# A change to a kernel

A Trainium2 kernel in Tile for eight cores. Each change is traced through the code before it is run; then its result is given, and at the end why.

## The inputs

From the reference program:

~~~python
kernel_name = 'mk_decoder_postln_d1_seqx_r8_cc8c5e'
~~~

The reference program's inputs, by name, type and shape, before any split over the cores:

~~~text
x: bfloat16 [32, 64, 256]
ctx_2048: bfloat16 [32, 64, 256]
L0_attn_w_project: bfloat16 [768, 256]
L0_attn_w_out: bfloat16 [256, 256]
L0_xattn_Wq: bfloat16 [64, 64]
L0_xattn_bq: bfloat16 [64]
L0_xattn_Wk: bfloat16 [64, 64]
L0_xattn_bk: bfloat16 [64]
L0_xattn_Wv: bfloat16 [64, 64]
L0_xattn_bv: bfloat16 [64]
L0_xattn_Wo: bfloat16 [64, 64]
L0_xattn_bo: bfloat16 [64]
L0_ffn_w1: bfloat16 [1024, 256]
L0_ffn_b1: bfloat16 [1024]
L0_ffn_ln_g: bfloat16 [1024]
L0_ffn_ln_b: bfloat16 [1024]
L0_ffn_w2: bfloat16 [256, 1024]
L0_ffn_b2: bfloat16 [256]
~~~

## The kernel

This version passes the check below.

~~~python
import math
import numpy as np
import ml_dtypes
import concourse.bass as bass
import concourse.tile as tile
from concourse import mybir
F32 = mybir.dt.float32
BF = mybir.dt.bfloat16
F16 = mybir.dt.float16
ACT = mybir.ActivationFunctionType
ALU = mybir.AluOpType
AX = mybir.AxisListType
EPS = 1e-5
MAGIC = 1536.0
WMAGIC = 192.0
SH = ("core_a", "core_b", "hbm")
def input_shard_spec():
    return {"x": (SH, None, None), "ctx_2048": (SH, None, None)}
def _consts():
    a = np.zeros((128, 192), np.float32)
    a[:, 0:128] = np.eye(128)
    k = np.arange(128) % 64
    a[:, 128:192] = np.where(k[:, None] > np.arange(64)[None, :], -1e9, 0.0)
    c = np.zeros((128, 512), np.float32)
    kc = 8
    inv = 1.0 / 10000.0 ** (np.arange(0, kc, 2, dtype=np.float32) / kc)
    f = np.arange(256, dtype=np.float32)[:, None] * inv[None, :].astype(np.float32)
    pos = np.concatenate([f, f], axis=-1)
    cos, sin = np.cos(pos).T, np.sin(pos).T
    c[:, 0:256] = np.tile(np.concatenate([cos, sin, cos, sin]), (4, 1))
    c[:, 256:512] = np.tile(np.concatenate([cos, cos, sin, sin]), (4, 1))
    R = np.zeros((8, 8), np.float32)
    for i in range(4):
        R[i, i + 4] = -1.0
        R[i + 4, i] = 1.0
    I8 = np.eye(8, dtype=np.float32)
    e = np.zeros((64, 640), np.float32)
    for h in range(8):
        for blk, (mq, mk) in enumerate([(I8, I8), (R, I8), (I8, R), (R, R)]):
            e[8 * h:8 * h + 8, 32 * h + 8 * blk:32 * h + 8 * blk + 8] = mq.T
            e[8 * h:8 * h + 8, 256 + 32 * h + 8 * blk:256 + 32 * h + 8 * blk + 8] = mk.T
    e[:, 512:576] = np.eye(64)
    e[:, 576:640] = np.eye(64)
    return [v.astype(ml_dtypes.bfloat16) for v in (a, c, e)]
def _constf():
    c = np.zeros((128, 4), np.float32)
    par = (np.arange(128) // 16) % 2
    c[:, 0] = par == 0
    c[:, 1] = par == 1
    c[:, 2] = -0.5
    return c
FLOOR = 1e-5 * math.sqrt(EPS)
def kernel(tc, ins, outs):
    nc = tc.nc
    out = outs[0][:, :, :]
    ins = {k: v[tuple(slice(None) for _ in v.shape)] for k, v in ins.items()}
    V, S, G, PE = nc.vector, nc.scalar, nc.gpsimd, nc.tensor
    ca, cc_, ce = _consts()
    ca_d = nc.inline_tensor(ca, name="kconst_a")
    cc_d = nc.inline_tensor(cc_, name="kconst_c")
    ce_d = nc.inline_tensor(ce, name="kconst_e")
    cf_d = nc.inline_tensor(_constf(), name="kconst_f")
    with tc.sbuf_pool(name="wp", bufs=1) as wp, \
         tc.sbuf_pool(name="work", bufs=2) as wk:
        def sb(name, shape, dt=BF):
            return wp.tile(shape, dt, name=name)
        ring = [0]
        def psS(dt=F32, n=1024, k=None):
            if k is None:
                k = ring[0] % 3
                ring[0] += 1
            return pools[0].tile([128, n], dt, name="psS%d" % k, tag="S%d" % k, bufs=1)
        def psm(shape, dt=F32, tag="M"):
            return pools[0].tile(shape, dt, name="ps" + tag, tag=tag, bufs=1)
        pools = [None]
        xs = sb("xs", [128, 2, 256])
        wpj = sb("wpj", [128, 6, 256])
        wou = sb("wou", [128, 2, 256])
        ca = sb("ca", [128, 192])
        ct = sb("ct", [128, 512])
        ce = sb("ce", [64, 640])
        cf = sb("cf", [128, 4], F32)
        cx = sb("cx", [128, 2, 256])
        wq = sb("wq", [64, 4, 64])
        bi = sb("bi", [64, 4])
        w1 = sb("w1", [128, 8, 256])
        w2 = sb("w2", [128, 2, 1024])
        b1z = sb("b1z", [128, 1024])
        lg = sb("lg", [128, 1024])
        lb = sb("lb", [128, 1024])
        b2 = sb("b2", [128, 256])
        SP = nc.sync
        wpv = ins["L0_attn_w_project"].rearrange("(c p) d -> p c d", p=128)
        SP.dma_start(out=ca[:], in_=ca_d[:, :])
        S.dma_start(out=wpj[:, 0:4], in_=wpv[:, 0:4])
        SP.dma_start(out=xs[:], in_=ins["x"].flatten_outer_dims().rearrange("(p q) d -> q p d", q=128))
        S.dma_start(out=wpj[:, 4:6], in_=wpv[:, 4:6])
        nc.scalar.preload_act_table_set("natural_log_exp_and_others")
        SP.dma_start(out=cf[:], in_=cf_d[:, :])
        SP.dma_start(out=ce[:], in_=ce_d[:, :])
        SP.dma_start(out=wou[:], in_=ins["L0_attn_w_out"].rearrange("(c p) d -> p c d", p=128))
        SP.dma_start(out=cx[:], in_=ins["ctx_2048"].flatten_outer_dims().rearrange("(p q) d -> q p d", q=128))
        SP.dma_start(out=ct[:], in_=cc_d[:, :])
        SP.dma_start(out=w1[:], in_=ins["L0_ffn_w1"].rearrange("(c p) d -> p c d", p=128))
        SP.dma_start(out=w2[:], in_=ins["L0_ffn_w2"].rearrange("(c p) d -> p c d", p=128))
        for i, n in ((1, "Wk"), (0, "Wq"), (2, "Wv"), (3, "Wo")):
            G.dma_start(out=wq[:, i, :], in_=ins["L0_xattn_" + n])
        with nc.allow_non_contiguous_dma(reason="bias columns"):
            for i, n in ((1, "bk"), (0, "bq"), (2, "bv"), (3, "bo")):
                G.dma_start(out=bi[:, i:i + 1], in_=ins["L0_xattn_" + n].unsqueeze(1))
        ident, maskn = ca[:, 0:128], ca[:, 128:192]
        trq, trk = ct[:, 0:256], ct[:, 256:512]
        eqk = [ce[:, 0:256], ce[:, 256:512]]
        dup64 = ce[:, 512:640]
        mh = cf[:, 2:3]
        vab = sb("vab", [128, 2, 2, 16, 17])
        wxT = sb("wxT", [128, 2, 2, 256])
        wbd = sb("wbd", [128, 2, 128])
        dz = [sb("dz%d" % p, [128, 128]) for p in range(2)]
        vpad = [sb("vpad%d" % p, [128, 2, 2, 1024]) for p in range(2)]
        onesf = sb("onesf", [128, 128], F32)
        wrm = sb("wrm", [128, 512])
        V.memset(wrm[:], 0.0)
        V.memset(vab[:], 0.0)
        for p in range(2):
            V.memset(vab[0:64, p, 0, :, 16:17], 1.0)
            V.memset(vab[64:128, p, 1, :, 16:17], 1.0)
        V.memset(wxT[:], 0.0)
        V.memset(wbd[:], 0.0)
        def vdiag(p, sc, bb, off):
            t = vpad[p][:, sc, bb, :]
            return bass.AP(t.tensor, t.offset + off, [list(t.ap[0]), [136, 8], [1, 8]])
        def vpad_init(p):
            G.memset(vpad[p][:].bitcast(F32), 0.0)
            for sc in range(2):
                for bb in range(2):
                    G.memset(vdiag(p, sc, bb, 64 * (1 - bb)), 1.0)
        vpad_init(0)
        vpad_init(1)
        G.memset(b1z[:].bitcast(F32), 0.0)
        G.memset(onesf[:], 1.0)
        for p in range(2):
            G.memset(dz[p][:], 0.0)
        SP.dma_start(out=b1z[0:1, :], in_=ins["L0_ffn_b1"].unsqueeze(0))
        SP.dma_start(out=lg[:], in_=ins["L0_ffn_ln_g"].partition_broadcast(128))
        SP.dma_start(out=lb[:], in_=ins["L0_ffn_ln_b"].partition_broadcast(128))
        SP.dma_start(out=b2[:], in_=ins["L0_ffn_b2"].partition_broadcast(128))
        xT = [sb("xT%d" % p, [128, 2, 128]) for p in range(2)]
        wpT = sb("wpT", [128, 2, 768])
        woT = sb("woT", [128, 2, 256])
        qT = [[sb("qT%d%d" % (p, e), [128, 2, 128]) for e in range(2)] for p in range(2)]
        kT = [sb("kT%d" % p, [128, 2, 128]) for p in range(2)]
        PT = [sb("PT%d" % p, [128, 4, 4, 64]) for p in range(2)]
        rcs = sb("rcs", [128, 2, 16, 1], F32)
        x1 = [sb("x1_%d" % p, [128, 256]) for p in range(2)]
        sts = {}
        def masks(p):
            sts[p] = [psm([128, 256], tag="B%d" % j) for j in range(4)]
            for j in range(4):
                PE.matmul(sts[p][j][:].rearrange("k (a q) -> k a q", a=4), ident,
                          maskn.unsqueeze(1).to_broadcast([128, 4, 64]), start=True, stop=False, skip_group_check=True)
        def trans4(dst, src):
            for dh in range(2):
                for c in range(2):
                    PE.transpose(dst[:, dh, c * 128:(c + 1) * 128], src[:, c, dh * 128:(dh + 1) * 128], ident)
        def x_trans(p, dst):
            for dh in range(2):
                PE.transpose(dst[:, dh, :], xs[:, p, dh * 128:(dh + 1) * 128], ident)
            V.tensor_copy(xT[p][:], dst)
        def proj(p, o_, b0):
            for c in range(2):
                for dh in range(2):
                    PE.matmul(o_[:, c, :], wpT[:, dh, b0 + c * 128:b0 + (c + 1) * 128], xT[p][:, dh, :], start=dh == 0, stop=dh == 1)
        def proj_v(p, o_):
            for dh in range(2):
                PE.matmul(o_, xT[p][:, dh, :], wpT[:, dh, 512:768], start=dh == 0, stop=dh == 1)
            cp = V.tensor_copy if p == 0 else S.copy
            cp(vab[0:64, p, 0, :, 0:16], o_[0:64].rearrange("q (h c) -> q h c", c=16))
            cp(vab[64:128, p, 1, :, 0:16], o_[64:128].rearrange("q (h c) -> q h c", c=16))
        def scores(p):
            for c in range(2):
                for par in range(2):
                    for bb in range(2):
                        for j in range(4):
                            o = (c * 2 + par) * 64
                            PE.matmul(sts[p][j][64 * bb:64 * bb + 64, o:o + 64],
                                      kT[p][32 * j:32 * j + 32, c, 64 * bb:64 * bb + 64],
                                      qT[p][par][32 * j:32 * j + 32, c, 64 * bb:64 * bb + 64],
                                      start=False, stop=True, skip_group_check=True)
            for j in range(4):
                S.activation(PT[p][:, j].rearrange("k a q -> k (a q)"), sts[p][j][:], ACT.Exp, scale=0.25)
        def layernorm(o, s, nm):
            st6 = wk.tile([128, 6], F32, name=nm + "_st")
            mv = wk.tile([128, 2], F32, name=nm + "_mv")
            ve = wk.tile([128, 1], F32, name=nm + "_ve")
            rs = wk.tile([128, 1], F32, name=nm + "_rs")
            V.bn_stats(st6[:], s)
            V.bn_aggr(mv[:], st6[:])
            V.tensor_scalar(ve[:], mv[:, 1:2], EPS, None, ALU.add)
            G.tensor_tensor(rs[:], ve[:], mh, ALU.pow)
            yield
            V.tensor_scalar(o, s, mv[:, 0:1], rs[:], ALU.subtract, ALU.mult)
            return mv, rs
        def self_tail(p, tags="MMM"):
            o = psm([128, 16, 17], tag=tags[0])
            for h in range(16):
                c, j, par = h // 8, (h % 8) // 2, h % 2
                for bb in range(2):
                    PE.matmul(o[64 * bb:64 * bb + 64, h], PT[p][:, j, c * 2 + par, :], vab[:, p, bb, h], start=True, stop=True)
            yield
            att = wk.tile([128, 16, 16], BF, name="att")
            V.reciprocal(rcs[:, p], o[:, :, 16:17])
            V.tensor_tensor(att[:], o[:, :, 0:16], rcs[:, p].to_broadcast([128, 16, 16]), ALU.mult)
            yield
            af = att[:].rearrange("q h c -> q (h c)")
            t = psm([128, 2, 128], BF, tag=tags[1])
            for dh in range(2):
                PE.transpose(t[:, dh, :], af[:, dh * 128:(dh + 1) * 128], ident)
            aT = wk.tile([128, 2, 128], BF, name="aT")
            V.tensor_copy(aT[:], t[:])
            yield
            t = psm([128, 256], tag=tags[2])
            for dh in range(2):
                PE.matmul(t[:], aT[:, dh, :], woT[:, dh, :], start=dh == 0, stop=dh == 1)
            s1 = wk.tile([128, 256], F32, name="s1")
            V.tensor_tensor(s1[:], t[:], xs[:, p, :], ALU.add)
            yield from layernorm(x1[p][:], s1[:], "ln1")
        bx = sb("bx", [128, 5], F32)
        bvd = sb("bvd", [128, 1])
        KS = [[sb("KS%d%d" % (p, g), [128, 2, 256]) for g in range(2)] for p in range(2)]
        QS = [[sb("QS%d%d" % (p, g), [128, 2, 256]) for g in range(2)] for p in range(2)]
        def cross_wx(i, t):
            for half in range(2):
                PE.matmul(t[64 * half:64 * half + 64, :], wq[:, i, :], eqk[i], start=True, stop=True)
            S.copy(wxT[0:64, i, 0, :], t[0:64, :])
            S.copy(wxT[64:128, i, 1, :], t[64:128, :])
        def cross_wbd(t):
            for i in range(2):
                for half in range(2):
                    PE.matmul(t[64 * half:64 * half + 64, i, :], wq[:, 2 + i, :], ident[0:64, 0:64], start=True, stop=True)
            S.copy(wbd[0:64, :, 0:64], t[0:64])
            S.copy(wbd[64:128, :, 64:128], t[64:128])
        def cross_bias(t):
            for i in range(2):
                for g in range(2):
                    PE.matmul(t[:, 2 * i + g:2 * i + g + 1], eqk[i][:, g * 128:(g + 1) * 128], bi[:, i:i + 1], start=True, stop=True)
            PE.matmul(t[:, 4:5], dup64, bi[:, 2:3], start=True, stop=True)
            S.copy(bx[:, 0:4], t[:, 0:4])
            S.copy(bvd[:], t[:, 4:5])
        def cross_bias_o(t):
            PE.matmul(t[:], wbd[:, 1, :], bvd[:], start=True, stop=False)
            PE.matmul(t[:], dup64, bi[:, 3:4], start=False, stop=True)
            S.copy(bx[:, 4:5], t[:])
        def rope_mm(t, i, g, src):
            for bb in range(2):
                PE.matmul(t[:, bb, :], wxT[:, i, bb, g * 128:(g + 1) * 128], src, start=True, stop=True)
        def ks_stt(p, g, t):
            V.scalar_tensor_tensor(KS[p][g][:], t, bx[:, 2 + g:3 + g], trk.unsqueeze(1).to_broadcast([128, 2, 256]), ALU.add, ALU.mult)
        def ks_evac(p, g, t):
            kb = wk.tile([128, 2, 256], BF, name="kb")
            S.activation(kb[:], t, ACT.Identity, bias=bx[:, 2 + g:3 + g])
            G.tensor_tensor(KS[p][g][:], kb[:], trk.unsqueeze(1).to_broadcast([128, 2, 256]), ALU.mult)
        def qs_evac(p, g, t, bbs=(0, 1)):
            for bb in bbs:
                V.scalar_tensor_tensor(QS[p][g][:, bb, :], t[:, bb, :], bx[:, g:g + 1], trq, ALU.add, ALU.mult)
        def v_mm(p, t):
            for sc in range(2):
                PE.matmul(t[:, sc].rearrange("p b c -> p (b c)"), cx[:, p, sc * 128:(sc + 1) * 128], wbd[:, 0, :], start=True, stop=True)
        def v_evac(p, t):
            for sc in range(2):
                for bb in range(2):
                    V.tensor_copy(vdiag(p, sc, bb, 64 * bb), t[:, sc, bb, :].rearrange("p (h c) -> p h c", c=8))
        isq = 1.0 / math.sqrt(8.0)
        Lden = sb("Lden", [128, 2, 256], F32)
        on = [sb("on%d" % p, [128, 256]) for p in range(2)]
        x2 = [sb("x2_%d" % p, [128, 256]) for p in range(2)]
        def norm_cols(p, bb, cs, acc):
            hi, lo = slice(64 * bb, 64 * bb + 64), slice(64 - 64 * bb, 128 - 64 * bb)
            r = wk.tile([128, 256], F32, name="rden")
            S.activation(Lden[hi, p, cs], acc[lo, bb, cs], ACT.Ln)
            S.activation(r[hi, cs], Lden[hi, p, cs], ACT.Exp, scale=-1.0)
            V.tensor_tensor(on[p][hi, cs], acc[hi, bb, cs], r[hi, cs], ALU.mult)
        accs = {}
        pend = []
        def flush():
            for p, bb, heads, pt, first, last in pend:
                if first:
                    if bb == 0:
                        accs[p] = psm([128, 2, 256], tag="A")
                acc = accs[p]
                for k, h in enumerate(heads):
                    for sc in range(2):
                        PE.matmul(acc[:, bb, :], vpad[p][:, sc, bb, h * 128:(h + 1) * 128], pt[:, k, sc, :],
                                  start=first and k == 0 and sc == 0, stop=last and k == 1 and sc == 1)
                if last:
                    norms.append((p, bb, slice(0, 256), acc))
            pend.clear()
        norms = []
        def run_norms():
            for a_ in norms:
                norm_cols(*a_)
            norms.clear()
        def batch(p, bb, g, mid=None):
            st = [psS().rearrange("s (j c t) -> s j c t", j=2, c=2) for _ in range(2)]
            for sc in range(2):
                for j in range(4):
                    PE.matmul(st[j // 2][:, j % 2, sc, :], KS[p][g][32 * j:32 * j + 32, bb, sc * 128:(sc + 1) * 128],
                              QS[p][g][32 * j:32 * j + 32, bb, :], start=True, stop=True)
            items = []
            for u in range(2):
                pt = wk.tile([128, 2, 2, 256], BF, name="pt", bufs=6)
                S.activation(pt[:], st[u][:], ACT.Exp, scale=isq)
                if u == 0:
                    run_norms()
                h0 = g * 4 + 2 * u
                items.append((p, bb, (h0, h0 + 1), pt, h0 == 0, h0 == 6))
            if mid:
                mid()
            flush()
            pend.extend(items)
        lnst = {}
        def cross_tail(p):
            t = psm([128, 256])
            PE.matmul(t[:], wbd[:, 1, :], on[p][:], start=True, stop=True)
            s2 = wk.tile([128, 256], F32, name="s2")
            V.scalar_tensor_tensor(s2[:], t[:], bx[:, 4:5], x1[p][:], ALU.add, ALU.add)
            lnst[p] = yield from layernorm(x2[p][:], s2[:], "ln2")
        ws = sb("ws", [128, 4], F32)
        mw = sb("mw", [128, 2], F32)
        iw = sb("iw", [128, 2], F32)
        w1T = sb("w1T", [128, 2, 1024])
        w2T = sb("w2T", [128, 8, 256])
        identh = sb("identh", [128, 128], F16)
        wfl = [w1[:].rearrange("p c d -> p (c d)"), w2[:].rearrange("p c d -> p (c d)")]
        wz = [sb("wz%d" % i, [128, 2048]) for i in range(2)]
        def w_abs(i, eng, ks):
            for k in ks:
                aj = wk.tile([128, 1024], BF, name="aj")
                if eng is S:
                    S.activation(aj[:], wfl[i][:, k * 1024:(k + 1) * 1024], ACT.Abs, accum_out=ws[:, 2 * i + k:2 * i + k + 1])
                else:
                    V.tensor_reduce(ws[:, 2 * i + k:2 * i + k + 1], wfl[i][:, k * 1024:(k + 1) * 1024], AX.X, ALU.add, apply_absolute_value=True)
        def w_scale():
            t = psm([128, 4])
            PE.matmul(t[:], onesf[:], ws[:], start=True, stop=True)
            wt = wk.tile([128, 2], F32, name="wt")
            V.tensor_reduce(wt[:], t[:].rearrange("p (i k) -> p i k", k=2), AX.X, ALU.add)
            V.tensor_scalar(mw[:], wt[:], 1.0 / 262144.0, 1e-5, ALU.mult, ALU.max)
            V.reciprocal(iw[:], mw[:])
        def w_quant(i, k):
            ks = slice(k * 1024, (k + 1) * 1024)
            wc = wk.tile([128, 1024], BF, name="wc")
            V.tensor_scalar(wc[:], wfl[i][:, ks], iw[:, i:i + 1], WMAGIC, ALU.mult, ALU.add)
            V.tensor_scalar(wz[i][:, ks], wc[:], WMAGIC - 1.0, WMAGIC + 1.0, ALU.max, ALU.min)
        def w_trans(i, q, tag="M"):
            t = psm([128, 1024], BF, tag=tag)
            for c in range(8):
                if i == 0:
                    src = wz[0][:, c * 256 + q * 128:c * 256 + q * 128 + 128]
                else:
                    ic, dd = q * 4 + c // 2, c % 2
                    src = wz[1][:, dd * 1024 + ic * 128:dd * 1024 + ic * 128 + 128]
                PE.transpose(t[:, c * 128:(c + 1) * 128], src, ident)
            dst = w1T[:, q, :] if i == 0 else w2T[:, q * 4:(q + 1) * 4, :].rearrange("p c d -> p (c d)")
            V.tensor_scalar(dst, t[:], WMAGIC, None, ALU.subtract)
        every = sb("every", [128, 2, 8, 256])
        mine = sb("mine", [128, 2, 256])
        def col(nm):
            return wk.tile([128, 1], F32, name=nm)
        hs = [slice(0, 512), slice(512, 1024)]
        fst = [{}, {}]
        def ffn_quant(p):
            F = fst[p]
            mv, rs = lnst[p]
            ms, rr, am, tq, qs, a, dq, hdq, idq = [col("f%d" % i) for i in range(9)]
            V.tensor_reduce(am[:], x2[p][:], AX.X, ALU.max, apply_absolute_value=True)
            V.tensor_scalar(tq[:], am[:], FLOOR, 1.0 / 127.0, ALU.max, ALU.mult)
            V.reciprocal(qs[:], tq[:])
            xq = wk.tile([128, 256], F16, name="xq")
            V.tensor_scalar(xq[:], x2[p][:], qs[:], MAGIC, ALU.mult, ALU.add)
            V.scalar_tensor_tensor(ms[:], rs[:], mv[:, 1:2], rs[:], ALU.mult, ALU.mult)
            V.tensor_scalar(ms[:], ms[:], EPS, None, ALU.add)
            G.tensor_tensor(rr[:], ms[:], mh, ALU.pow)
            t = psm([128, 2, 128], F16)
            for dh in range(2):
                PE.transpose(t[:, dh, :], xq[:, dh * 128:(dh + 1) * 128], identh[:])
            xqT = wk.tile([128, 2, 128], BF, name="xqT")
            yield
            V.tensor_scalar(xqT[:], t[:], MAGIC, 127.0, ALU.subtract, ALU.min)
            V.tensor_scalar(a[:], am[:], rr[:], 1e-5, ALU.mult, ALU.max)
            V.tensor_scalar(dq[:], a[:], mw[:, 0:1], 1.0 / 127.0, ALU.mult, ALU.mult)
            V.reciprocal(idq[:], dq[:])
            V.tensor_copy(dz[p][:, 0:1], idq[:])
            V.tensor_scalar(hdq[:], dq[:], 0.5, None, ALU.mult)
            t = psm([128, 128], BF)
            PE.transpose(t[:], dz[p][:], ident)
            dzT = wk.tile([128, 128], BF, name="dzT")
            yield
            V.tensor_copy(dzT[:], t[:])
            F.update(xqT=xqT, dzT=dzT, hdq=hdq)
        def ffn_mm1(p):
            F = fst[p]
            u = psS(k=p)
            for h in hs:
                for dh in range(2):
                    PE.matmul(u[:, h], F["xqT"][:, dh, :], w1T[:, dh, h], start=dh == 0, stop=False)
            for h in hs:
                PE.matmul(u[:, h], F["dzT"][:], b1z[:, h], start=False, stop=True)
            F["u"] = u
        def ffn_act(p):
            F = fst[p]
            u, hdq = F["u"], F["hdq"]
            th = wk.tile([128, 1024], F32, name="th")
            sl = wk.tile([128, 1024], F32, name="sl")
            ge = wk.tile([128, 1024], BF, name="ge")
            st = wk.tile([128, 2, 6], F32, name="fst")
            for h in hs:
                S.activation(th[:, h], u[:, h], ACT.Tanh, scale=hdq[:])
            for h in hs:
                yield
                V.scalar_tensor_tensor(sl[:, h], th[:, h], 1.0, u[:, h], ALU.add, ALU.mult)
                S.activation(ge[:, h], sl[:, h], ACT.Gelu, scale=hdq[:])
            for i, h in enumerate(hs):
                yield
                V.bn_stats(st[:, i, :], ge[:, h])
            mv2 = wk.tile([128, 2], F32, name="fmv")
            V.bn_aggr(mv2[:], st[:].rearrange("p a b -> p (a b)"))
            ve, r2, ssq, am2, tq2, qs2, rr2, a2, dq2 = [col("g%d" % i) for i in range(9)]
            V.tensor_scalar(ve[:], mv2[:, 1:2], EPS, None, ALU.add)
            G.tensor_tensor(r2[:], ve[:], mh, ALU.pow)
            x2b = wk.tile([128, 256], BF, name="x2b")
            G.tensor_tensor(x2b[:], x2[p][:], b2[:], ALU.add)
            yield
            z = wk.tile([128, 1024], BF, name="z")
            y = wk.tile([128, 1024], BF, name="y")
            V.scalar_tensor_tensor(z[:], ge[:], mv2[:, 0:1], lg[:], ALU.subtract, ALU.mult)
            yield
            V.scalar_tensor_tensor(y[:], z[:], r2[:], lb[:], ALU.mult, ALU.add)
            sq = wk.tile([128, 1024], BF, name="sq")
            S.activation(sq[:], y[:], ACT.Square, accum_out=ssq[:])
            yield
            V.tensor_reduce(am2[:], y[:], AX.X, ALU.max, apply_absolute_value=True)
            V.tensor_scalar(tq2[:], am2[:], FLOOR, 1.0 / 127.0, ALU.max, ALU.mult)
            V.reciprocal(qs2[:], tq2[:])
            yq = wk.tile([128, 1024], F16, name="yq")
            yqT = wk.tile([128, 1024], BF, name="yqT")
            ts = [psS(F16, 512, k=2), psm([128, 512], F16)]
            for i, h in enumerate(hs):
                V.tensor_scalar(yq[:, h], y[:, h], qs2[:], MAGIC, ALU.mult, ALU.add)
                for c in range(4):
                    cc = slice(i * 512 + c * 128, i * 512 + (c + 1) * 128)
                    PE.transpose(ts[i][:, c * 128:(c + 1) * 128], yq[:, cc], identh[:])
            V.tensor_scalar(ssq[:], ssq[:], 1.0 / 1024.0, EPS, ALU.mult, ALU.add)
            G.tensor_tensor(rr2[:], ssq[:], mh, ALU.pow)
            yield
            o = psm([128, 256], tag="A")
            for i, h in enumerate(hs):
                V.tensor_scalar(yqT[:, h], ts[i][:], MAGIC, 127.0, ALU.subtract, ALU.min)
                for c in range(4 * i, 4 * i + 4):
                    PE.matmul(o[:], yqT[:, c * 128:(c + 1) * 128], w2T[:, c, :], start=c == 0, stop=c == 7)
            V.tensor_scalar(a2[:], am2[:], rr2[:], 1e-5, ALU.mult, ALU.max)
            V.tensor_scalar(dq2[:], a2[:], mw[:, 1:2], 1.0 / 127.0, ALU.mult, ALU.mult)
            yield
            s3 = wk.tile([128, 256], F32, name="s3")
            V.scalar_tensor_tensor(s3[:], o[:], dq2[:], x2b[:], ALU.mult, ALU.add)
            yield from layernorm(mine[:, p, :], s3[:], "ln3")
        def exchange(p):
            with tc.collective(replica_groups=[list(range(8))], shared_outs=[every[:, p]], sems=1) as cc:
                (recv,) = cc.sems
                inc = cc.remote_dma_broadcast_einops(every[:, p], mine[:, p, :], remote_sem=recv, repeat="R p f -> S p R f")
                cc.wait_inc(recv, inc, acquire=[every[:, p]])
            nc.sync.dma_start(out=out.flatten_outer_dims().rearrange("(r p q) d -> p q r d", r=8, p=2)[p], in_=every[:, p])
        def run(gen, n=99):
            for _ in range(n):
                if next(gen, "end") == "end":
                    return
        E = mybir.EngineType
        def warm(n, cols=512, tag="B0"):
            wt_ = psm([128, 512], tag=tag)
            for _ in range(n):
                PE.matmul(wt_[:, 0:cols], wrm[:, 0:128], wrm[:, 0:cols], start=True, stop=True)
        with tc.manual_schedule(engines={E.PE, E.Activation, E.DVE, E.Pool}):
          with tc.psum_pool(name="ps1", bufs=1) as ps1:
            pools[0] = ps1
            T2 = [128, 2, 256]
            warm(5)
            masks(0)
            mt = psm([128, 2, 128], BF, "B4")
            x_trans(0, mt[:])
            tq_ = psm(T2, BF, "B5")
            trans4(tq_, wpj[:, 0:2])
            S.copy(wpT[:, :, 0:256], tq_[:])
            tk_ = psm(T2, BF, "B6")
            trans4(tk_, wpj[:, 2:4])
            V.tensor_copy(wpT[:, :, 256:512], tk_[:])
            q0 = psm([128, 2, 128], tag="B4")
            proj(0, q0, 0)
            S.activation(qT[0][0][:], q0[:], ACT.Copy, scale=cf[:, 0:1])
            tv_ = psm(T2, BF, "B7")
            trans4(tv_, wpj[:, 4:6])
            k0 = psm([128, 2, 128], tag="B5")
            proj(0, k0, 256)
            V.tensor_copy(kT[0][:], k0[:])
            V.tensor_scalar(qT[0][1][:], q0[:], cf[:, 1:2], None, ALU.mult)
            S.copy(wpT[:, :, 512:768], tv_[:])
            xt1 = psm([128, 2, 128], BF, "B6")
            x_trans(1, xt1[:])
            scores(0)
            v0 = psm([128, 256], tag="B7")
            proj_v(0, v0[:])
            q1 = psm([128, 2, 128], tag="B4")
            proj(1, q1, 0)
            k1 = psm([128, 2, 128], tag="B5")
            proj(1, k1, 256)
            V.tensor_scalar(qT[1][1][:], q1[:], cf[:, 1:2], None, ALU.mult)
            to_ = psm(T2, BF, "B6")
            trans4(to_, wou)
            st0 = self_tail(0, ("B7", "B4", "B5"))
            run(st0, 1)
            S.activation(qT[1][0][:], q1[:], ACT.Copy, scale=cf[:, 0:1])
            S.copy(woT[:], to_)
            run(st0, 1)
            V.tensor_copy(kT[1][:], k1[:])
            wx = psm([128, 256], tag="B0")
            cross_wx(1, wx[:])
            wx = psm([128, 256], tag="B1")
            cross_wx(0, wx[:])
            bt = psm([128, 2, 64], tag="B2")
            cross_wbd(bt)
            run(st0, 1)
            cbt = psm([128, 5], tag="B3")
            cross_bias(cbt)
            ks0 = psm(T2, tag="B6")
            rope_mm(ks0, 1, 0, cx[:, 0, :])
            run(st0, 1)
            ks_stt(0, 0, ks0[:])
            ks1 = psm(T2, tag="B7")
            rope_mm(ks1, 1, 1, cx[:, 0, :])
            ks_evac(0, 1, ks1[:])
            masks(1)
            vp0 = psm([128, 2, 2, 64], tag="B4")
            v_mm(0, vp0)
            scores(1)
            ks2 = psm(T2, tag="B5")
            rope_mm(ks2, 1, 0, cx[:, 1, :])
            ks_evac(1, 0, ks2[:])
            run(st0)
            v_evac(0, vp0)
            v1t = psm([128, 256], tag="B4")
            qa = psm(T2, tag="B6")
            rope_mm(qa, 0, 0, x1[0][:])
            qb = psm(T2, tag="B5")
            rope_mm(qb, 0, 1, x1[0][:])
            for bb in range(2):
                qs_evac(0, 0, qa, (bb,))
                qs_evac(0, 1, qb, (bb,))
            ks3 = psm(T2, tag="B7")
            rope_mm(ks3, 1, 1, cx[:, 1, :])
            proj_v(1, v1t[:])
            ks_evac(1, 1, ks3[:])
          with tc.psum_pool(name="ps2", bufs=1, reuse_waits="tile") as ps2:
            pools[0] = ps2
            ring[0] = 0
            st1 = self_tail(1)
            batch(0, 0, 0)
            run(st1, 2)
            batch(0, 0, 1, lambda: run(st1, 1))
            def m2():
                run(st1, 1)
            batch(0, 1, 0, m2)
            vp1 = psm([128, 2, 2, 64])
            v_mm(1, vp1)
            cbo = psm([128, 1])
            run(st1)
            v_evac(1, vp1)
            cross_bias_o(cbo)
            w_abs(0, V, (0, 1))
            def m3(g):
                qa = psm(T2)
                rope_mm(qa, 0, g, x1[1][:])
                qs_evac(1, g, qa)
            batch(0, 1, 1, lambda: m3(0))
            m3(1)
            w_abs(1, V, (0, 1))
            batch(1, 0, 0, w_scale)
            V.tensor_copy(identh[:], ident)
            w_quant(0, 0)
            w_quant(0, 1)
            ct0 = cross_tail(0)
            batch(1, 0, 1, lambda: run(ct0, 1))
            w_trans(0, 0)
            run(ct0)
            batch(1, 1, 0, lambda: w_trans(0, 1))
            fq0 = ffn_quant(0)
            run(fq0, 1)
            w_quant(1, 0)
            w_quant(1, 1)
            batch(1, 1, 1, lambda: run(fq0))
            ffn_mm1(0)
            flush()
            run_norms()
            w_trans(1, 0)
            fa0 = ffn_act(0)
            fa1 = ffn_act(1)
            ct1 = cross_tail(1)
            run(ct1, 1)
            run(fa0, 2)
            run(ct1)
            fq1 = ffn_quant(1)
            run(fq1, 1)
            run(fa0, 1)
            run(fq1)
            ffn_mm1(1)
            w_trans(1, 1)
            run(fa0, 3)
            run(fa1, 2)
            run(fa0, 1)
            run(fa1, 1)
            run(fa0, 2)
            run(fa1, 2)
            run(fa0, 2)
            run(fa1, 1)
            run(fa0)
            exchange(0)
            run(fa1)
            exchange(1)
~~~

## The check

Each version is built for the chip and then run in the instruction-level simulator with its race detector on. The run must end, and the outputs must be finite and agree with the reference within bounds. A version can fail by a data race, a semaphore race, a deadlock, NaN or inf, wrong values, a read of memory that it has not written, or a refusal by the build. The simulator fills memory that was never written with NaN and refuses most reads of bytes that still belong to an earlier tile. Tile gives a tile its slot at its first write; tiles of one tag take their slots in the order in which the code first writes them, while other ready work may be reordered; a deadlock over slots is found when the kernel is built.

## Change 1, to the kernel above

~~~diff
--- before.py
+++ after.py
@@ -250,7 +250,7 @@
         def cross_bias_o(t):
             PE.matmul(t[:], wbd[:, 1, :], bvd[:], start=True, stop=False)
             PE.matmul(t[:], dup64, bi[:, 3:4], start=False, stop=True)
-            S.copy(bx[:, 4:5], t[:])
+            V.tensor_copy(bx[:, 4:5], t[:])
         def rope_mm(t, i, g, src):
             for bb in range(2):
                 PE.matmul(t[:, bb, :], wxT[:, i, bb, g * 128:(g + 1) * 128], src, start=True, stop=True)
@@ -340,18 +340,21 @@
                     S.activation(aj[:], wfl[i][:, k * 1024:(k + 1) * 1024], ACT.Abs, accum_out=ws[:, 2 * i + k:2 * i + k + 1])
                 else:
                     V.tensor_reduce(ws[:, 2 * i + k:2 * i + k + 1], wfl[i][:, k * 1024:(k + 1) * 1024], AX.X, ALU.add, apply_absolute_value=True)
-        def w_scale():
-            t = psm([128, 4])
-            PE.matmul(t[:], onesf[:], ws[:], start=True, stop=True)
-            wt = wk.tile([128, 2], F32, name="wt")
-            V.tensor_reduce(wt[:], t[:].rearrange("p (i k) -> p i k", k=2), AX.X, ALU.add)
-            V.tensor_scalar(mw[:], wt[:], 1.0 / 262144.0, 1e-5, ALU.mult, ALU.max)
-            V.reciprocal(iw[:], mw[:])
-        def w_quant(i, k):
+        def w_scale(i):
+            t = psm([128, 2])
+            PE.matmul(t[:], onesf[:], ws[:, 2 * i:2 * i + 2], start=True, stop=True)
+            wt = wk.tile([128, 1], F32, name="wt")
+            V.tensor_reduce(wt[:], t[:], AX.X, ALU.add)
+            V.tensor_scalar(mw[:, i:i + 1], wt[:], 1.0 / 262144.0, 1e-5, ALU.mult, ALU.max)
+            V.reciprocal(iw[:, i:i + 1], mw[:, i:i + 1])
+        wcs = {}
+        def w_q1(i, k):
             ks = slice(k * 1024, (k + 1) * 1024)
-            wc = wk.tile([128, 1024], BF, name="wc")
-            V.tensor_scalar(wc[:], wfl[i][:, ks], iw[:, i:i + 1], WMAGIC, ALU.mult, ALU.add)
-            V.tensor_scalar(wz[i][:, ks], wc[:], WMAGIC - 1.0, WMAGIC + 1.0, ALU.max, ALU.min)
+            wcs[i, k] = wk.tile([128, 1024], BF, name="wc", bufs=2)
+            G.tensor_scalar(wcs[i, k][:], wfl[i][:, ks], iw[:, i:i + 1], WMAGIC, ALU.mult, ALU.add)
+        def w_q2(i, k):
+            ks = slice(k * 1024, (k + 1) * 1024)
+            V.tensor_scalar(wz[i][:, ks], wcs[i, k][:], WMAGIC - 1.0, WMAGIC + 1.0, ALU.max, ALU.min)
         def w_trans(i, q, tag="M"):
             t = psm([128, 1024], BF, tag=tag)
             for c in range(8):
@@ -433,9 +436,17 @@
             yield
             z = wk.tile([128, 1024], BF, name="z")
             y = wk.tile([128, 1024], BF, name="y")
-            V.scalar_tensor_tensor(z[:], ge[:], mv2[:, 0:1], lg[:], ALU.subtract, ALU.mult)
-            yield
-            V.scalar_tensor_tensor(y[:], z[:], r2[:], lb[:], ALU.mult, ALU.add)
+            if p == 0:
+                nb = col("nb")
+                V.tensor_scalar(nb[:], mv2[:, 0:1], r2[:], -1.0, ALU.mult, ALU.mult)
+                S.activation(z[:], ge[:], ACT.Identity, scale=r2[:], bias=nb[:])
+                yield
+                V.tensor_tensor(z[:], z[:], lg[:], ALU.mult)
+                V.tensor_tensor(y[:], z[:], lb[:], ALU.add)
+            else:
+                V.scalar_tensor_tensor(z[:], ge[:], mv2[:, 0:1], lg[:], ALU.subtract, ALU.mult)
+                yield
+                V.scalar_tensor_tensor(y[:], z[:], r2[:], lb[:], ALU.mult, ALU.add)
             sq = wk.tile([128, 1024], BF, name="sq")
             S.activation(sq[:], y[:], ACT.Square, accum_out=ssq[:])
             yield
@@ -544,9 +555,13 @@
             ks2 = psm(T2, tag="B5")
             rope_mm(ks2, 1, 0, cx[:, 1, :])
             ks_evac(1, 0, ks2[:])
+            ks3 = psm(T2, tag="B7")
+            rope_mm(ks3, 1, 1, cx[:, 1, :])
+            v1t = psm([128, 256], tag="B0")
+            proj_v(1, v1t[:])
+            ks_evac(1, 1, ks3[:])
             run(st0)
             v_evac(0, vp0)
-            v1t = psm([128, 256], tag="B4")
             qa = psm(T2, tag="B6")
             rope_mm(qa, 0, 0, x1[0][:])
             qb = psm(T2, tag="B5")
@@ -554,56 +569,58 @@
             for bb in range(2):
                 qs_evac(0, 0, qa, (bb,))
                 qs_evac(0, 1, qb, (bb,))
-            ks3 = psm(T2, tag="B7")
-            rope_mm(ks3, 1, 1, cx[:, 1, :])
-            proj_v(1, v1t[:])
-            ks_evac(1, 1, ks3[:])
           with tc.psum_pool(name="ps2", bufs=1, reuse_waits="tile") as ps2:
             pools[0] = ps2
             ring[0] = 0
             st1 = self_tail(1)
             batch(0, 0, 0)
             run(st1, 2)
+            w_abs(0, V, (0,))
             batch(0, 0, 1, lambda: run(st1, 1))
-            def m2():
-                run(st1, 1)
-            batch(0, 1, 0, m2)
             vp1 = psm([128, 2, 2, 64])
             v_mm(1, vp1)
+            v_evac(1, vp1)
+            batch(0, 1, 0, lambda: run(st1, 1))
             cbo = psm([128, 1])
+            cross_bias_o(cbo)
+            w_abs(0, V, (1,))
             run(st1)
-            v_evac(1, vp1)
-            cross_bias_o(cbo)
-            w_abs(0, V, (0, 1))
+            V.tensor_copy(identh[:], ident)
             def m3(g):
                 qa = psm(T2)
                 rope_mm(qa, 0, g, x1[1][:])
                 qs_evac(1, g, qa)
-            batch(0, 1, 1, lambda: m3(0))
-            m3(1)
+            batch(0, 1, 1)
+            m3(0)
+            batch(1, 0, 0, lambda: m3(1))
+            w_scale(0)
+            w_q1(0, 0)
+            w_q1(0, 1)
             w_abs(1, V, (0, 1))
-            batch(1, 0, 0, w_scale)
-            V.tensor_copy(identh[:], ident)
-            w_quant(0, 0)
-            w_quant(0, 1)
             ct0 = cross_tail(0)
-            batch(1, 0, 1, lambda: run(ct0, 1))
-            w_trans(0, 0)
+            batch(1, 0, 1)
+            w_q2(0, 0)
+            w_q2(0, 1)
+            run(ct0, 1)
+            batch(1, 1, 0, lambda: w_trans(0, 0))
             run(ct0)
-            batch(1, 1, 0, lambda: w_trans(0, 1))
+            w_scale(1)
+            w_q1(1, 0)
+            w_q1(1, 1)
             fq0 = ffn_quant(0)
             run(fq0, 1)
-            w_quant(1, 0)
-            w_quant(1, 1)
-            batch(1, 1, 1, lambda: run(fq0))
-            ffn_mm1(0)
+            batch(1, 1, 1, lambda: w_trans(0, 1))
+            run(fq0)
             flush()
             run_norms()
-            w_trans(1, 0)
+            nc.scalar.preload_act_table_set("gelu_and_others")
+            ffn_mm1(0)
             fa0 = ffn_act(0)
             fa1 = ffn_act(1)
             ct1 = cross_tail(1)
             run(ct1, 1)
+            w_q2(1, 0)
+            w_q2(1, 1)
             run(fa0, 2)
             run(ct1)
             fq1 = ffn_quant(1)
@@ -611,16 +628,21 @@
             run(fa0, 1)
             run(fq1)
             ffn_mm1(1)
+            run(fa0, 2)
+            w_trans(1, 0)
             w_trans(1, 1)
-            run(fa0, 3)
+            run(fa0, 1)
+            run(fa1, 1)
+            run(fa0, 1)
+            run(fa1, 1)
+            run(fa0, 1)
+            run(fa1, 1)
+            run(fa0, 1)
             run(fa1, 2)
             run(fa0, 1)
             run(fa1, 1)
-            run(fa0, 2)
-            run(fa1, 2)
-            run(fa0, 2)
+            run(fa0)
             run(fa1, 1)
-            run(fa0)
             exchange(0)
             run(fa1)
             exchange(1)
~~~

### Trace

1. Hunks in order.
   - `cross_bias_o`: the evacuation of `bx[:, 4:5]` moves from ScalarE to VectorE.
   - `w_scale(i)`: one weight at a time; PSUM tag `M`, `[128, 2]`; columns of `ws`, `mw`, `iw`.
   - `w_quant` splits into `w_q1` on GpSimd (`wc`, `bufs=2`, kept in `wcs`) and `w_q2` on VectorE into `wz`.
   - `ffn_act`: for p=0 the normalisation is a ScalarE Identity with `scale=r2`, `bias=nb`, then two VectorE ops.
   - ps1: `ks3` (tag `B7`) and `v1t` (now tag `B0`) move ahead of `run(st0)`.
   - ps2: the order of batches, `v_mm(1)`, `m3`, `w_abs`, `w_scale`, `w_q1/w_q2`, `w_trans`, `ffn_quant` and the `fa0/fa1` steps changes; a gelu table preload is added. Most of these use tag `M`, which has one slot.

2. `cross_bias_o`. `V.tensor_copy(bx[:, 4:5], t[:])` reads fp32 PSUM and writes fp32 SBUF, legal for VectorE. Its reader is `cross_tail`, later in the code. `bvd` was filled in ps1 by `cross_bias`. Nothing is left open here.

3. `w_scale(i)`. Does each call see its `ws` columns written? `w_scale(0)` reads `ws[:, 0:2]`; `w_abs(0, V, (0,))` and `w_abs(0, V, (1,))` both stand before it. `w_scale(1)` reads `ws[:, 2:4]`; `w_abs(1, V, (0, 1))` stands before it. Summing two columns and scaling by 1/262144 gives the old mean.

4. `w_q1`. GpSimd reads `wfl`, `iw` and writes `wc`, all SBUF; it cannot touch PSUM and does not. The bf16 store near 192 has unit spacing, so rounding is as before. Slots of `wc`: (0,0) takes one and (0,1) the other; `w_q2(0,0)` and `w_q2(0,1)` read them before `w_q1(1,0)` and `w_q1(1,1)`, and weight 1's readers follow after `run(ct1, 1)`. Two buffers are enough.

5. `ffn_act` for p=0. `nb = -mean*r2`, so ScalarE gives `(ge-mean)*r2`; times `lg`, plus `lb`, is the same function with one more bf16 rounding. `r2` and `nb` are `[128,1]` SBUF pointers. The in-place `z` multiply covers identical ranges, which is not the partial overlap the Trainium skill warns of on its VectorE page.

6. ps1. `ks3` takes `B7` after `ks1`, whose reader is the ScalarE activation in `ks_evac(0, 1, ...)`, already issued. `v1t` takes `B0` after `sts[1][0]`, whose reader is the Exp in `scores(1)`; that stands earlier on ScalarE than the copies in `proj_v(1)`. `vab[:, 1]` is filled before `self_tail(1)`. `vp0` holds `B4` until `v_evac(0, vp0)`, and no later ps1 tile needs `B4`. No cycle there.

7. Tag `M` in ps2, from the start. `psm` gives `tag="M"` and `bufs=1`, so each tile must have its last reader before the next tile's first write can go ahead. The block runs under `manual_schedule` for PE, Activation, DVE and Pool, so the written order is taken as each queue's order.
   - `o` of `st1`: read by reciprocal and multiply within `run(st1, 2)`. Closed.
   - `t` of the transposes: read by the `aT` copy inside the mid of batch (0,0,1). Closed.
   - `vp1`: `v_evac(1, vp1)` follows at once.
   - Third `t` of `st1`: read by `s1` before the yield.
   - `cbo`, `qa` of `m3(0)`, `qa` of `m3(1)`, `w_scale(0)`: each is read in the same call or the next line.
   - `cross_tail(0)`: `s2` reads `t` before the layernorm yield.
   - `w_trans(0, 0)`: read by its own `V.tensor_scalar(dst, t[:], ...)`.
   - `w_scale(1)`: read by its own reduce.

8. The next `M` tile is in `ffn_quant(0)`. `run(fq0, 1)` executes up to its first `yield`. Before it: `t = psm([128, 2, 128], F16)` and two `PE.transpose(t[:, dh, :], ...)`. After it: `V.tensor_scalar(xqT[:], t[:], MAGIC, 127.0, ...)`. So this `t` is written and still unread when the generator stops.
   What is written between? The next line is `batch(1, 1, 1, lambda: w_trans(0, 1))`, and only then `run(fq0)`. In the old order the mid was `run(fq0)` itself, and the `w_quant` calls ahead of it used no PSUM.

9. Does `w_trans(0, 1)` need the same slot? `t = psm([128, 1024], BF, tag=tag)` with `tag="M"` by default: yes, the single `M` slot. Follow the queues.
   - PE: the eight transposes of `w_trans(0, 1)` must wait until fq0's `t` is released, which needs the VectorE read into `xqT`.
   - VectorE order: `w_trans`'s `V.tensor_scalar(dst, t[:], WMAGIC, ...)` comes in the mid of the batch, ahead of the `xqT` read in `run(fq0)`.
   - That `dst` op waits for the PE transposes.
   So PE waits for VectorE's later instruction, and VectorE is held at an earlier one that waits for PE. It is a closed cycle, with no dependence on timing.

10. Could any escape exist? A second buffer: no, `bufs=1`. Another tag: the lambda passes none. A reorder on VectorE: the manual schedule names `E.DVE`. Even with VectorE free to reorder, the PE order would still place `w_trans`'s slot after fq0's `t`, but the fixed DVE order decides it.

11. Remaining places, briefly. Tag `A`: `run_norms()` in batch (1,0,1) reads `accs[0]` before `flush` opens `accs[1]`; `run_norms()` precedes later uses. For p=1, `run(fq1, 1)`, `run(fa0, 1)`, `run(fq1)` puts no `M` tile between, since that fa0 step is only a VectorE/ScalarE half. `w_trans(1, 0)` and `(1, 1)` come when fa0 has made five steps; its `ts[1]` on `M` arrives at the eighth and is read at the ninth, with fa1 only at its third in between. These hold.

12. Forecast. One certain fault: the slot cycle on `M` between the transposed `xq` of `ffn_quant(0)` and `w_trans(0, 1)`. It should be met while the kernel is built, before any number is computed, so rounding changes never come into play.

Verdict before the run: it deadlocks (chance of passing: 3 in 100).

### Result

The version deadlocked.

~~~text
concourse.bass_interp.DeadlockException: Deadlock detected!
Tile psM_826 (needed by I-827, InstMatmult from kernel.py::366) is waiting for a slot of tag 'M' of pool 'ps2' (bufs=1); all of that tag's slots are held by psM_804.
If the tiles on a line above must be live at the same time, raise bufs= for their tag or give some of them another tag.
Core 0, ins I-828, InstMatmult from kernel.py::366 deadlocked waiting for instruction I-827, InstMatmult from kernel.py::366 to start in instruction I-828
Core 0, ins I-829, InstMatmult from kernel.py::366 deadlocked waiting for instruction I-828, InstMatmult from kernel.py::366 to start in instruction I-829
Core 0, ins I-831, InstMatmult from kernel.py::366 deadlocked waiting for instruction I-830, InstMatmult from kernels/tile_own_4
~~~

## Trying a fix

Steps 8 and 9 found this fault. psM_804 is the transposed xq tile left unread by `run(fq0, 1)`. Counting instructions from it through `batch(1, 1, 1, ...)` makes psM_826 the tile of `w_trans(0, 1)`, and I-827 its first transpose. That transpose has to follow `run(fq0)`.

~~~diff
--- before.py
+++ after.py
@@ -610,6 +610,6 @@
             fq0 = ffn_quant(0)
             run(fq0, 1)
-            batch(1, 1, 1, lambda: w_trans(0, 1))
-            run(fq0)
+            batch(1, 1, 1, lambda: run(fq0))
+            w_trans(0, 1)
             flush()
             run_norms()
~~~

With `run(fq0)` as the mid, both `M` tiles of `ffn_quant(0)` are read before `w_trans(0, 1)` writes its own, and `w1T` is still complete before `ffn_mm1(0)`. No tile or byte is added. The later `M` and `A` tiles each close before the next opens. What remains is what the deadlock hid: the extra bf16 rounding in `z`, the GpSimd `wc` and the gelu preload. None looks wrong, so passing is likely. Chance of passing: 88 in 100.

The patched version passed the check.

The run confirms that the slot cycle was the only fault the check found; the patched version was not run on a chip. The patch cures the fault by order alone. It gives up `w_trans(0, 1)` as the mid of the batch. "That transpose has to follow `run(fq0)`" is too strong: `w_trans(0, 1)` could also stand before `run(fq0, 1)`, once `w_q2(0, 0)` and `w_q2(0, 1)` are issued.

## Why change 1 failed

A one-slot tag cannot open a tile while an earlier tile's last read is queued behind the new tile's reader. The rule comes from `bufs=1` in `psm`, the written order of the queues, and the message. Before the change, `w_trans(0, 1)` ran inside `batch(1, 1, 0, ...)`, before `fq0` existed, and the mid of `batch(1, 1, 1, ...)` was `run(fq0)` itself.

On a chip. The build stops while the instructions are being ordered, so no program exists and nothing reaches a chip.

The trace in hindsight. The forecast was right by the right cause. Steps 8 and 9 decided it, and they hold.

Steps 7 and 10 rested on an assumption, that `manual_schedule` keeps the written order per engine; the printed lines of the message show it on PE only. The trace named no second fault, and the run of the patched version showed none. Its pass bears out what the trace held of `wc`, `B0` and `B7`, and covers the gelu preload, which the trace listed but did not weigh, as far as the simulator goes.

To carry over. When work is moved between the steps of a generator under a fixed per-engine order, list which one-slot PSUM tiles are written but unread at each `yield`, and where something that runs before the resume that reads such a tile opens another of the same tag, check that the unread tile's last read does not wait, directly or through a queue, for the new tile to be written.
